# A change to a kernel

A Trainium2 kernel in raw Bass. Each change is traced through the code before it is run; then its result is given, and at the end why.

## The inputs

From the reference program:

~~~python
kernel_name = 'mk_adaln_ffn_d2_seqx_r4_cb9d26'
~~~

The reference program's inputs, by name, type and shape:

~~~text
x: float32 [4, 512, 256]
cond_8: float32 [4, 8]
L0_cond_weight: float32 [8, 256, 256]
L0_cond_mask: float32 [256, 256]
L0_cond_bias: float32 [256]
L0_ffn_router_w: float32 [8, 256]
L0_ffn_expert_weights: float32 [8, 256, 256]
L1_cond_W_base: float32 [256, 256]
L1_cond_b_base: float32 [256]
L1_cond_As: float32 [8, 16, 256]
L1_cond_Bs: float32 [8, 256, 16]
L1_ffn_gate_w: float32 [256, 8]
L1_ffn_exp_gate: float32 [8, 256, 352]
L1_ffn_exp_up: float32 [8, 256, 352]
L1_ffn_exp_down: float32 [8, 352, 256]
L1_ffn_sh_gate: float32 [2, 256, 352]
L1_ffn_sh_up: float32 [2, 256, 352]
L1_ffn_sh_down: float32 [2, 352, 256]
~~~

## The kernel

This version passes the check below. Parts that the changes do not touch are left out, as marked.

~~~python
from contextlib import ExitStack
import concourse.bass as bass
from concourse import mybir
ALU = mybir.AluOpType
ACT = mybir.ActivationFunctionType
AX = mybir.AxisListType
F32 = mybir.dt.float32
F16 = mybir.dt.float16
I32 = mybir.dt.int32
P = 128
HI, LO = 0, 1
PASSES = ((HI, HI), (LO, HI), (HI, LO))
SWB = 64.0
SH0 = SWB
SX = 8.0
SW = 64.0
SWC = 32.0
SH1 = SX * SWC
SA = 512.0
LORA_SCALE = 2.0
EPS_TOPK = 1e-6
FAR = 1e30
def build_program(nc, cond_gt, cond_er, xT, x, wc, mask, bias0, router, w0, wbase, bias1, lora_a, lora_b,
                  gate, w1, out):
    _, KT, N = xT.shape
    D = KT * P
    B = cond_er.shape[1]
    GH, _, TQ = wc.shape[1:4]
    Q = P // TQ
    E = gate.shape[2]
    S = N // B
    NT = N // P
    TPB = S // P
    PAIRS = E // 2
    PW = 2 * D
    NEXP, WE = w1.shape[1:]
    FT = 3
    F = (WE - FT * D) // (2 * KT)
    FS = [min(P, F - P * f) for f in range(FT)]
    SHARED = NEXP - E
    FLAT = NEXP * WE
    NP = NT
    PIECE = FLAT // NP
    SHARES = 8
    K_TOP = 2
    HALF = P // 2
    TILES = ((N * K_TOP + E * (HALF - 1)) // HALF + 1) // 2
    FULL = (N * K_TOP // HALF - E) // 2
    OWNERS = FULL + 2 * (TILES - FULL)
    PAD = E
    MIXED = TILES - FULL
    CYCLE = TILES // (MIXED + 1)
    TURNS = MIXED - 1
    TWO = NT // 2
    SF = SHARED * F
    REST = SF % P
    ST = SF // P + 1
    SR = [P] * (ST - 1) + [REST]
    DOWN_PASSES = [((HI, HI), (LO, HI), (HI, LO))] * (ST - 1) + [((HI, HI), (HI, LO))]
    EARLY = 3 * ST
    DOWN = {ST + 1: 0, EARLY - 1: 1, EARLY + 1: 2}
    WARM = 8
    SCALED = {EARLY + 1: (0, 1), EARLY + 3: (2,), B * ST - 1: (3,)}
    ROW = 2 * D
    DUMMY = 2 * P
    ENTRIES = K_TOP * NT
    w1_flat = w1.rearrange("p e w -> p (e w)")
    token_store = nc.dram_tensor("token_store", (N, ROW), F16).ap()
    results = nc.dram_tensor("results", (DUMMY + K_TOP * N, D), F32).ap()
    with ExitStack() as ctx:
        def sb(name, shape, dt, where=ctx):
            return where.enter_context(nc.sbuf_tensor(name, shape, dt))
        def sem(name):
            return ctx.enter_context(nc.semaphore(name))
        def flat(ap):
            return ap.rearrange("p a b -> p (a b)")
        xrow = sb("xrow", [P, NT, ROW], F16)
        own_gu = xrow[:].rearrange("p t w -> p (t w)")[:, 0:2 * KT * 2 * F].rearrange("p (a w) -> p a w", a=2)
# ... lines 79 to 93 left out
        before = sb("before", [P, P], F16)
        ones16 = sb("ones16", [P, P], F16)
        lane16 = sb("lane16", [P, P], F16)
        tile16 = sb("tile16", [P, TILES], F16)
        order16 = sb("order16", [P, ENTRIES], F16)
        lane = sb("lane", [P, 1], F32)
        dummy = sb("spare", [P, TILES], F32)
        slot_hi = sb("slot_hi", [P, ENTRIES], F32)
        slot_lo = sb("slot_lo", [P, ENTRIES], F32)
        inv = sb("inv", [P, 2, TILES], F32)
        row_f = sb("row_f", [P, TILES], F32)
        aux_f = sb("aux_f", [P, TILES], F32)
        row_in = sb("row_in", [P, TILES], I32)
        row_out = sb("row_out", [P, TILES], I32)
# ... lines 108 to 120 left out
        whole = sb("whole", [P, E], I32)
        scan = sb("scan", [P, 3, PAD + 2 * E], F32)
        base = sb("base", [P, 2, E], F32)
# ... lines 124 to 128 left out
        te = sb("te", [1, OWNERS], I32)
        te7 = sb("te7", [1, TURNS, 2 * CYCLE - 1], I32)
# ... lines 131 to 165 left out
        YW = 2 * K_TOP * TPB * D
        yg = [yg0[:]] + [w1s[:, HI, FLAT - (n + 1) * YW:FLAT - n * YW].bitcast(F32)
                         .rearrange("p (k t d) -> p k t d", k=K_TOP, t=TPB) for n in range(B - 1)]
        bank = [ctx.enter_context(nc.psum_tensor(f"bank{i}", [P, 512], F32)) for i in range(8)]
        bank16 = [b[:].bitcast(F16) for b in bank]
        names = (
# ... lines 172 to 238 left out
            "s_rcx",
            "s_rd",
            "s_ry",
            "s_w1",
# ... lines 243 to 247 left out
        sm = {n: sem(n) for n in names}
# ... lines 249 to 256 left out
        SMALL = 16 * 5
        PARTS = [slice(0, TPB), slice(TPB, NT)]
        ALL = slice(0, NT)
        block = ctx.enter_context(nc.Block())
        def w_gu(hl, k, g, f):
            full = SF - REST
            o = k * 2 * SF + (g * full + f * P if f < ST - 1 else 2 * full)
            return w1s[:, hl, o:o + (P if f < ST - 1 else 2 * REST)]
        def w_dn(hl, f):
            o = KT * 2 * SF + f * D
            return w1s[:, hl, o:o + D]
        def chunk(c, hl):
            return xs[:, c * TPB:(c + 1) * TPB, hl].rearrange("p t k n -> p k t n")
        def side(i):
            return i % 2
        def h_bank(i):
            return bank[(i + 4) % 6 if i < B * KT else 4 + i % 2]
        def turned():
            return bank[6][:, 0:2 * D].rearrange("p (t k n) -> p t k n", t=2, k=KT)
        def known(i):
            return not isinstance(i, int) or 0 <= i < TILES
        def again(i):
            return not isinstance(i, int) or i >= 2
        def mixed(i):
            return i % CYCLE == 0 and 0 < i < TILES
        def slot_tile(i):
            return FULL + i // CYCLE - 1 if mixed(i) else i - i // CYCLE
        def owner(i):
            return FULL + 2 * (i // CYCLE - 1) if mixed(i) else slot_tile(i)
        def landed(i, par):
            return i * 8 + (16 - 8 * par)
        def run_tiles(eng, step, ahead):
            for s in range(-2, 3):
                step(s, s % 2)
            pairs = (TILES - 3 - ahead) // 2
            with eng.Fori(0, pairs) as j:
                step(j * 2 + 3, 1)
                step(j * 2 + 4, 0)
            for s in range(3 + 2 * pairs, TILES + 1):
                step(s, s % 2)
        @block.sync
        def _(sp):
# ... lines 299 to 303 left out
            def load_x(c):
                sp.dma_start(x_in[c], xT[:, :, c * S:(c + 1) * S]).then_inc(s_xin[c], 16)
            def load_w0(j):
                sp.dma_start(w0_in[j], w0[:, :, j * PW:(j + 1) * PW]).then_inc(s_w0in[j], 16)
# ... lines 308 to 322 left out
            def keep(c):
                sp.wait_ge(sm["s_rows"], (c + 1) * TPB)
                sp.dma_start(token_store[c * S:(c + 1) * S, :].rearrange("(t p) w -> p t w", p=P),
                             xrow[:, c * TPB:(c + 1) * TPB]).then_inc(sm["s_tok"], 16)
# ... lines 327 to 331 left out
                    keep(i // 4 - 2)
            keep(2)
            keep(3)
            sp.wait_ge(sm["s_idx"], 1)
            sp.wait_ge(sm["s_tok"], 16 * B)
            sp.wait_ge(sm["s_pclo"], NP)
            for n in range(MIXED):
                at = nc.values_load_multi_w_load_instructions(
                    te[0:1, FULL + 2 * n + 1:FULL + 2 * n + 2], engines=(nc.sync.engine,), min_val=SHARED * WE,
                    max_val=(NEXP - 1) * WE,
                    skip_runtime_bounds_check_because="the table's entries are clamped where it is made")[1][0]
                if n:
                    sp.wait_ge(sm["s_ru"], CYCLE * n + 1)
                sp.dma_start(own_gu, w1s[:, :, bass.ds(at, KT * 2 * F)]).then_inc(sm["s_own_gu"], 16)
                if n:
                    sp.wait_ge(sm["s_rd"], CYCLE * n + 1)
                sp.dma_start(own_dn, w1s[:, :, bass.ds(at + KT * 2 * F, FT * D)]).then_inc(sm["s_own_dn"], 16)
            sp.wait_ge(s_put[0], 16 * ((TILES + 1) // 2))
            sp.wait_ge(s_put[1], 16 * (TILES // 2))
            for c in range(B):
                for k in range(K_TOP):
                    at = DUMMY + k * N + c * S
                    sp.dma_start(yg[c][:, k], results[at:at + S, :].rearrange("(t p) d -> p t d", p=P)
                                 ).then_inc(s_yg[c], 16)
            for t in range(0, NT, 2):
                sp.wait_ge(sm["s_acc"], t + 2)
                sp.wait_ge(sm["s_cmb"], t + 2)
                sp.dma_start(out[:, t:t + 2], x1[:, t:t + 2]).then_inc(sm["s_out"], 16)
            sp.wait_ge(sm["s_out"], 16 * TWO)
        @block.gpsimd
        def _(pool):
            done = [0]
            def link(ins):
                done[0] += 1
                ins.then_inc(sm["s_pool"], 1)
                pool.wait_ge(sm["s_pool"], done[0])
            link(nc.gpsimd.memset(ident[:], 0.0))
            link(nc.gpsimd.affine_select(out=ident[:], in_=ident[:], compare_op=ALU.not_equal, fill=1.0, base=0,
                                         pattern=[[-1, P]], channel_multiplier=1))
            nc.gpsimd.iota(lane16[:], [[1, P]], base=0, channel_multiplier=0, allow_small_or_imprecise_dtypes=True)
            nc.gpsimd.iota(tile16[:], [[1, TILES]], base=0, channel_multiplier=0,
                           allow_small_or_imprecise_dtypes=True)
            nc.gpsimd.iota(order16[:], [[1, ENTRIES]], base=2, channel_multiplier=0,
                           allow_small_or_imprecise_dtypes=True)
            nc.gpsimd.iota(lane[:], [[0, 1]], base=0, channel_multiplier=1, allow_small_or_imprecise_dtypes=True)
            nc.gpsimd.iota(dummy[:], [[0, TILES // 2], [P, 2]], base=0, channel_multiplier=1,
                           allow_small_or_imprecise_dtypes=True)
            nc.gpsimd.iota(rank_e[:], [[-1, E]], base=E, channel_multiplier=0, allow_small_or_imprecise_dtypes=True)
            nc.gpsimd.iota(tile_no[:, 0:FULL], [[2, FULL], [0, 2 * E]], base=0, channel_multiplier=0,
                           allow_small_or_imprecise_dtypes=True)
            nc.gpsimd.iota(tile_no[:, FULL:], [[1, OWNERS - FULL], [0, 2 * E]], base=2 * FULL, channel_multiplier=0,
                           allow_small_or_imprecise_dtypes=True)
            nc.gpsimd.memset(scan[:], 0.0)
            nc.gpsimd.memset(sel16[:], 0.0)
            link(nc.gpsimd.memset(ones16[:], 1.0))
            nc.gpsimd.affine_select(out=ident16[:], in_=ones16[:], compare_op=ALU.is_equal, fill=0.0, base=0,
                                    pattern=[[-1, P]], channel_multiplier=1)
            nc.gpsimd.affine_select(out=before[:], in_=ones16[:], compare_op=ALU.is_gt, fill=0.0, base=0,
                                    pattern=[[1, P]], channel_multiplier=-1).then_inc(sm["s_const"], 1)
            for i in range(NP):
                pool.wait_ge(sm["s_pcsc"], i + 1)
                for n in range(SHARES):
                    part = slice(n * PIECE // SHARES, (n + 1) * PIECE // SHARES)
                    at = slice(i * PIECE + part.start, i * PIECE + part.stop)
                    ins = nc.gpsimd.tensor_tensor(w1s[:, LO, at], piece[:, i % 2, part], w1s[:, HI, at], ALU.subtract)
                ins.then_inc(sm["s_pclo"], 1)
            pool.wait_ge(sm["s_tok"], 16 * B)
            pool.wait_ge(sm["s_rowid"], 1)
            def fetch(i):
                if i >= 2:
                    pool.wait_ge(sm["s_ra"], i - 1)
                pool.indirect_dma_start(rows[:, i % 2], None, token_store,
                                        bass.IndirectOffsetOnAxis(row_in[:, slot_tile(i):slot_tile(i) + 1], 0)
                                        ).then_inc(s_row[i % 2], 16)
            def put(i):
                pool.wait_ge(sm["s_ry"], i + 1)
                pool.indirect_dma_start(results,
                                        bass.IndirectOffsetOnAxis(row_out[:, slot_tile(i):slot_tile(i) + 1], 0),
                                        yb[:, i % 2], None).then_inc(s_put[i % 2], 16)
            for s in range(-4, TILES + 1):
# ... lines 412 to 415 left out
            for t in range(NT):
                c, q = t // TPB, t % TPB
                if t % TPB == 0 and c != B - 1:
                    pool.wait_ge(sm["s_acc"], (c + 1) * TPB)
                pool.wait_ge(sm["s_scaled"], t + 1)
                nc.gpsimd.tensor_tensor(x1[:, t], x1[:, t], yg[c][:, 0, q], ALU.add).then_inc(sm["s_add1"], 1)
        @block.scalar
        def _(act):
            def h_hi(layer, c):
                act.wait_ge(sm["s_bsc"], 1)
                for o in range(KT):
                    i = layer * B * KT + c * KT + o
                    act.wait_ge(sm["s_h"], i + 1)
                    nc.scalar.activation(hs[:, HI, o, c * S:(c + 1) * S], h_bank(i)[:], ACT.Identity,
                                         bias=b_sc[:, layer, o:o + 1]).then_inc(sm["s_hhi"], 1)
            def w0_hi(j):
                act.wait_ge(s_w0in[j], 16)
                nc.scalar.activation(w0s[:, HI, :, j * PW:(j + 1) * PW], w0_in[j], ACT.Copy,
                                     scale=SW).then_inc(sm["s_w0hi"], 1)
# ... lines 435 to 444 left out
            def exps(n, tiles, scale):
                act.wait_ge(sm["s_exq"], n + 1)
                nc.scalar.activation(ex[:, tiles], ex[:, tiles], ACT.Exp, scale=scale).then_inc(sm["s_exp"], 1)
# ... lines 448 to 457 left out
            def add_bias(t):
                nc.scalar.activation(x1[:, t], x1[:, t], ACT.Identity, bias=BIAS[:, t:t + 1]).then_inc(sm["s_bias"], 1)
            def tr_hi(m):
                act.wait_ge(sm["s_tr"], m + 1)
                nc.scalar.activation(xs[:, 2 * m:2 * m + 2, HI], turned(), ACT.Copy, scale=SX).then_inc(sm["s_trhi"], 1)
            def copy_rows(c, tiles=(0, TPB - 1)):
                for t in range(c * TPB + tiles[0], c * TPB + tiles[1] + 1):
                    act.wait_ge(sm["s_rt"], t + 1)
                    nc.scalar.activation(xrow[:, t], bank16[4 + t % 2][:, 0:2 * D],
                                         ACT.Copy).then_inc(sm["s_rows"], 1)
            def split_piece(i):
                act.wait_ge(s_piece[i], 16)
                nc.scalar.activation(w1s[:, HI, i * PIECE:(i + 1) * PIECE], piece[:, i % 2], ACT.Copy,
                                     scale=SW).then_inc(sm["s_pchi"], 1)
                act.wait_ge(sm["s_pchi"], i + 1)
                nc.scalar.activation(piece[:, i % 2], piece[:, i % 2], ACT.Copy, scale=SW).then_inc(sm["s_pcsc"], 1)
            def wl_hi(b):
                act.wait_ge(sm["s_wlf"], b + 1)
                nc.scalar.activation(flat(wls[:, b, HI]), wl[:, b % 2], ACT.Copy).then_inc(sm["s_wlhi"], 1)
# ... lines 477 to 500 left out
            def shared_act(i):
                c, f, p = i // ST, i % ST, side(i)
                M = SR[f]
# ... lines 504 to 520 left out
            for i in range(EARLY):
                shared_act(i)
                if i == ST + 1:
                    exps(2, ALL, 1.0 / (SH1 * SW))
            def step(s, par):
                i, q = s + 1, 1 - par
                if known(i):
                    act.wait_ge(sm["s_rg"], i + 1)
                    if again(i):
                        act.wait_ge(sm["s_rprod"], i - 1)
                    nc.scalar.activation(sil[:, q, 0:F], bank[2 * q][:, 0:F], ACT.Silu,
                                         scale=1.0 / (SH1 * SW)).then_inc(sm["s_rsil"], 1)
                    act.wait_ge(sm["s_rprod"], i + 1)
                    if again(i):
                        act.wait_ge(sm["s_rc"], i - 1)
                    nc.scalar.activation(ract[:, q, HI], prod[:, q, 0:F], ACT.Copy).then_inc(sm["s_rhi"], 1)
                i = s - 1
                if known(i):
                    act.wait_ge(sm["s_rd"], i + 1)
                    if again(i):
                        act.wait_ge(s_put[q], landed(i - 2, q))
                    nc.scalar.activation(yb[:, q], bank[6 + q][:, 0:D], ACT.Copy).then_inc(sm["s_ry"], 1)
# ... lines 543 to 554 left out
        def _(dve):
            done = [0]
            def link(ins):
                done[0] += 1
                ins.then_inc(sm["s_dve"], 1)
                dve.wait_ge(sm["s_dve"], done[0])
            def h_lo(layer, c):
                for o in range(KT):
                    i = layer * B * KT + c * KT + o
                    dve.wait_ge(sm["s_hhi"], i + 1)
                    nc.vector.scalar_tensor_tensor(hs[:, LO, o, c * S:(c + 1) * S], h_bank(i)[:],
                                                   b_sc[:, layer, o:o + 1], hs[:, HI, o, c * S:(c + 1) * S],
                                                   ALU.add, ALU.subtract).then_inc(sm["s_hlo"], 1)
            def masked(b):
                dve.wait_ge(sm["s_mixed"], b + 1)
                nc.vector.scalar_tensor_tensor(wacc[:, b], bank[b][:], SWB, mask_in[:], ALU.mult,
                                               ALU.mult).then_inc(sm["s_wacc"], 1)
            def w0_lo(j):
                dve.wait_ge(sm["s_w0hi"], j + 1)
                cols = slice(j * PW, (j + 1) * PW)
                nc.vector.scalar_tensor_tensor(w0s[:, LO, :, cols], w0_in[j], SW, w0s[:, HI, :, cols],
                                               ALU.mult, ALU.subtract).then_inc(sm["s_w0lo"], 1)
# ... lines 577 to 597 left out
            def each(a, tiles):
                return a[:, tiles].unsqueeze(2).to_broadcast([P, tiles.stop - tiles.start, E])
            def per_expert(a):
                return a.unsqueeze(1).to_broadcast([P, NT, E])
            def top(src, best, onehot, tiles):
                h = tiles.stop - tiles.start
                link(nc.vector.tensor_reduce(best[:, tiles], src, AX.X, ALU.max))
                link(nc.vector.tensor_tensor(t1[:, tiles], src, each(best, tiles), ALU.is_equal))
                link(nc.vector.tensor_tensor(t1[:, tiles], t1[:, tiles],
                                             rank_e[:].unsqueeze(1).to_broadcast([P, h, E]), ALU.mult))
                link(nc.vector.tensor_reduce(K1[:, tiles], t1[:, tiles], AX.X, ALU.max))
                link(nc.vector.tensor_tensor(onehot[:, tiles], t1[:, tiles], each(K1, tiles), ALU.is_equal))
            def largest(tiles):
                top(lg[:, tiles], M1, oh1, tiles)
                nc.vector.tensor_tensor(ex[:, tiles], lg[:, tiles], each(M1, tiles),
                                        ALU.subtract).then_inc(sm["s_exq"], 1)
            def second(tiles):
                link(nc.vector.scalar_tensor_tensor(t2[:, tiles], oh1[:, tiles], -FAR, lg[:, tiles], ALU.mult, ALU.add))
                top(t2[:, tiles], M2, oh2, tiles)
                link(nc.vector.tensor_tensor(t1[:, tiles], oh1[:, tiles], oh2[:, tiles], ALU.add))
# ... lines 618 to 632 left out
            def take_logits(layer, part, tiles):
                dve.wait_ge(sm["s_log"], 5 if layer else 2 * part + 1)
                at = bank[6 + layer][:, tiles.start * E:tiles.stop * E].rearrange("p (t e) -> p t e", e=E)
                ins = nc.vector.tensor_copy(lg[:, tiles], at)
                ins.then_inc(sm["s_lg"], 1)
                dve.wait_ge(sm["s_lg"], 2 * layer + part + 1)
# ... lines 639 to 647 left out
            def tr_lo(m):
                dve.wait_ge(sm["s_trhi"], m + 1)
                nc.vector.scalar_tensor_tensor(xs[:, 2 * m:2 * m + 2, LO], turned(), SX, xs[:, 2 * m:2 * m + 2, HI],
                                               ALU.mult, ALU.subtract).then_inc(sm["s_trlo"], 1)
            def lora_scaled(b):
                if b >= 2:
                    dve.wait_ge(sm["s_lora"], b - 1)
                nc.vector.tensor_scalar(lbw[:, b % 2], lb[:], ercol[:, b:b + 1], LORA_SCALE * SWC, ALU.mult,
                                        ALU.mult).then_inc(sm["s_lbw"], 1)
            def wl_sum(b):
                dve.wait_ge(sm["s_lora"], b + 1)
                nc.vector.scalar_tensor_tensor(wl[:, b % 2], wb_in[:], SWC, bank[7][:], ALU.mult,
                                               ALU.add).then_inc(sm["s_wlf"], 1)
                if b + 1 < B:
                    lora_scaled(b + 1)
            def wl_lo(b):
                dve.wait_ge(sm["s_wlhi"], b + 1)
                nc.vector.tensor_tensor(flat(wls[:, b, LO]), wl[:, b % 2], flat(wls[:, b, HI]),
                                        ALU.subtract).then_inc(sm["s_wllo"], 1)
# ... lines 667 to 718 left out
            def groups():
                dve.wait_ge(sm["s_rank"], 1)
                link(nc.vector.tensor_scalar(cnt[:], bank[6][:, NT * E:NT * E + E], float(HALF - 1), None, ALU.add))
                nc.vector.tensor_scalar(whole[:], cnt[:], 7, None, ALU.arith_shift_right)
                link(nc.vector.tensor_scalar(cnt[:], cnt[:], 6, None, ALU.arith_shift_right))
                nc.vector.tensor_scalar(scan[:, 0, PAD:PAD + E], whole[:], 2.0, None, ALU.mult)
                link(nc.vector.scalar_tensor_tensor(scan[:, 0, PAD + E:], whole[:], -2.0, cnt[:], ALU.mult, ALU.add))
                for a, b, d in ((0, 1, 1), (1, 2, 2), (2, 1, 4), (1, 2, 8)):
                    link(nc.vector.tensor_tensor(scan[:, b, PAD:], scan[:, a, PAD:], scan[:, a, PAD - d:PAD - d + 2 * E],
                                                 ALU.add))
            def jumps(step):
                rank = bank[6][:, 0:NT * E].rearrange("p (t e) -> p t e", t=NT)
                if step == 0:
# ... lines 732 to 737 left out
                if step == 1:
# ... lines 739 to 742 left out
                    dve.wait_ge(sm["s_ranked"], 1)
            def slots(step):
                if step == 0:
                    link(nc.vector.tensor_tensor(t1[:], oh1[:], t2[:], ALU.mult))
                    link(nc.vector.tensor_reduce(W1, t1[:], AX.X, ALU.add))
                if step == 1:
                    link(nc.vector.tensor_tensor(t1[:], oh2[:], t2[:], ALU.mult))
                    link(nc.vector.tensor_reduce(W2, t1[:], AX.X, ALU.add))
                    link(nc.vector.tensor_copy(idx[:], st[:, 7:9]))
                    link(nc.vector.tensor_scalar(idx[:], idx[:], 7, None, ALU.arith_shift_right))
                    link(nc.vector.tensor_copy(slot_hi[:], idx[:].rearrange("p k t -> p (k t)")))
                    link(nc.vector.scalar_tensor_tensor(slot_lo[:], slot_hi[:], -float(P),
                                                        st[:, 7:9].rearrange("p k t -> p (k t)"), ALU.mult, ALU.add))
            def hot_lanes(k):
                dve.wait_ge(sm["s_pclo"], NP)
                for n in range(k * ENTRIES // 8, (k + 1) * ENTRIES // 8):
                    nc.vector.tensor_scalar(hot_lo[:, n], lane16[:], slot_lo[:, n:n + 1], None, ALU.is_equal)
            def hot_tiles(step, part=0):
                n = slice(part * NT, (part + 1) * NT)
                shape = [P, NT, TILES]
                if step == 0:
                    nc.vector.tensor_tensor(hot_hi[:, n, 1], tile16[:].unsqueeze(1).to_broadcast(shape),
                                            slot_hi[:, n].unsqueeze(2).to_broadcast(shape),
                                            ALU.is_equal).then_inc(sm["s_even"], 1)
                if step == 1:
                    dve.wait_ge(sm["s_even"], 2)
                    nc.vector.tensor_scalar(hot_hi[:, :, 0], hot_hi[:, :, 1], lane[:, 0:1], None,
                                            ALU.mult).then_inc(sm["s_even"], 1)
                if step == 2:
                    dve.wait_ge(sm["s_even"], 3)
                    nc.vector.tensor_tensor(hot_hi[:, n, 1], hot_hi[:, n, 1],
                                            order16[:, n].unsqueeze(2).to_broadcast(shape),
                                            ALU.mult).then_inc(sm["s_hot"], 1)
            def slot_tokens():
                dve.wait_ge(sm["s_inv"], 1)
                nc.vector.tensor_copy(inv[:].rearrange("p a i -> p (a i)"), bank[7][:, 0:2 * TILES]
                                      ).then_inc(sm["s_taken"], 1)
                dve.wait_ge(sm["s_taken"], 1)
                link(nc.vector.scalar_tensor_tensor(row_f[:], inv[:, 1], float(P), inv[:, 0], ALU.mult, ALU.add))
                link(nc.vector.scalar_tensor_tensor(aux_f[:], inv[:, 1], 0.0, dummy[:], ALU.is_equal, ALU.mult))
                link(nc.vector.tensor_tensor(row_out[:], row_f[:], aux_f[:], ALU.add))
                link(nc.vector.tensor_scalar(aux_f[:], inv[:, 1], NT + 1.5, -float(N), ALU.is_gt, ALU.mult))
                link(nc.vector.scalar_tensor_tensor(row_f[:], row_f[:], -float(DUMMY), aux_f[:], ALU.add, ALU.add))
                nc.vector.tensor_scalar(row_in[:], row_f[:], 0.0, None, ALU.max).then_inc(sm["s_rowid"], 1)
            def tile_experts(step):
                if step == 0:
                    link(nc.vector.tensor_tensor(tile_no[:], tile_no[:],
                                                 scan[0:1, 2, PAD:].unsqueeze(1).to_broadcast([1, OWNERS, 2 * E]),
                                                 ALU.is_ge))
                    return
                if step == 1:
                    link(nc.vector.tensor_reduce(tef[:], tile_no[:], AX.X, ALU.add))
                    return
                link(nc.vector.tensor_scalar(odd[:], tef[:], E - 0.5, -float(E * WE), ALU.is_gt, ALU.mult))
                link(nc.vector.tensor_scalar(tef[:], tef[:], float(2 * E - 1), float(WE), ALU.min, ALU.mult))
                link(nc.vector.tensor_tensor(tef[:], tef[:], odd[:], ALU.add))
                link(nc.vector.tensor_scalar(te[:], tef[:], float(SHARED * WE), None, ALU.add))
                by, full = CYCLE - 1, te[:, owner(2):owner(2) + (CYCLE - 1) * (TURNS + 1)]
                full = full.rearrange("p (j n) -> p j n", n=by)
                half = te[:, FULL:FULL + 2 * MIXED].rearrange("p (j n) -> p j n", n=2)
                nc.vector.tensor_copy(te7[:, :, 0:by], full[:, 0:TURNS])
                nc.vector.tensor_copy(te7[:, :, by:CYCLE + 1], full[:, 1:TURNS + 1, 0:2])
                nc.vector.tensor_copy(te7[:, :, CYCLE + 1], half[:, 0:TURNS, 0])
                nc.vector.tensor_copy(te7[:, :, CYCLE + 2], half[:, 1:MIXED, 0]).then_inc(sm["s_idx"], 1)
            def combine(t):
                c, q = t // TPB, t % TPB
                dve.wait_ge(sm["s_add1"], t + 1)
                nc.vector.scalar_tensor_tensor(x1[:, t], yg[c][:, 1, q], W2[:, t:t + 1], x1[:, t],
                                               ALU.mult, ALU.add).then_inc(sm["s_cmb"], 1)
            def shared_dve(i, between=None):
                c, f, p = i // ST, i % ST, side(i)
                M = SR[f]
                up = bank[2 * p + 1][0:M] if f < ST - 1 else bank[2 * p][0:M]
                dve.wait_ge(sm["s_sil"], i + 1)
                if i >= 2:
# ... lines 818 to 825 left out
                dve.wait_ge(sm["s_ahi"], i + 1)
                low = acts[:, c % 2, f, LO] if f < ST - 1 else acts[REST:2 * REST, c % 2, f, HI]
                nc.vector.tensor_tensor(low, prod[0:M, p], acts[0:M, c % 2, f, HI],
                                        ALU.subtract).then_inc(sm["s_alo"], 1)
            def first_rows():
                for i in range(2):
                    dve.wait_ge(sm["s_ra"], i + 1)
                    nc.vector.tensor_copy(rT[:, i].rearrange("p a k n -> p (a k n)").bitcast(F32),
                                          bank[2 * i][:, 0:D]).then_inc(sm["s_rx"], 1)
# ... lines 835 to 855 left out
            for i in range(EARLY):
# ... lines 857 to 870 left out
                if i in DOWN:
                    accumulate(DOWN[i])
            def step(s, par):
                i, q = s - 1, 1 - par
                if known(i):
                    dve.wait_ge(sm["s_rc"], i + 1)
                    if again(i):
                        dve.wait_ge(sm["s_rd"], i - 1)
                    n = FT - 1
                    nc.vector.tensor_copy(aT[:, q, 0:n].rearrange("p f a n -> p (f a n)").bitcast(F32),
                                          bank[5][:, 0:n * P])
                    nc.vector.tensor_copy(aT[0:FS[n], q, n].rearrange("p a n -> p (a n)").bitcast(F32),
                                          bank[5][0:FS[n], n * P:FT * P]).then_inc(sm["s_rcx"], 1)
                i = s + 2
                if known(i) and again(i):
                    dve.wait_ge(sm["s_ra"], i + 1)
                    dve.wait_ge(sm["s_ru"], i - 1)
                    nc.vector.tensor_copy(rT[:, par].rearrange("p a k n -> p (a k n)").bitcast(F32),
                                          bank[4][:, 0:D]).then_inc(sm["s_rx"], 1)
                i = s + 1
                if known(i):
                    dve.wait_ge(sm["s_ru"], i + 1)
                    dve.wait_ge(sm["s_rsil"], i + 1)
                    nc.vector.scalar_tensor_tensor(prod[:, q, 0:F], bank[2 * q + 1][:, 0:F], SA / (SH1 * SW),
                                                   sil[:, q, 0:F], ALU.mult, ALU.mult).then_inc(sm["s_rprod"], 1)
                    dve.wait_ge(sm["s_rhi"], i + 1)
                    nc.vector.tensor_tensor(ract[:, q, LO], prod[:, q, 0:F], ract[:, q, HI],
                                            ALU.subtract).then_inc(sm["s_rlo"], 1)
# ... lines 899 to 915 left out
        def _(pe):
            def group(out_ap, terms, s=None):
                for i, (l, r) in enumerate(terms):
                    mm = nc.tensor.matmul(out_ap, l, r, start=(i == 0), stop=(i == len(terms) - 1))
                if s is not None:
                    mm.then_inc(sm[s], 1)
                return mm
            def pair(outs, upper, lower, s):
                for i in range(len(upper)):
                    for out_ap, terms in zip(outs, (upper, lower)):
                        l, r = terms[i]
                        mm = nc.tensor.matmul(out_ap, l, r, start=(i == 0), stop=(i == len(terms) - 1))
                mm.then_inc(sm[s], 1)
# ... lines 929 to 941 left out
            def project0(c):
                for o in range(KT):
                    i = c * KT + o
                    if i >= 6:
                        pe.wait_ge(sm["s_hlo"], i - 5)
                    group(h_bank(i)[:], [(wacc[:, c, k * D + o * P:k * D + (o + 1) * P], x_in[c][:, k])
                                         for k in range(KT)], "s_h")
            def project1(c):
                for o in range(KT):
                    i = B * KT + c * KT + o
                    pe.wait_ge(sm["s_hlo"], i - 1)
                    group(h_bank(i)[:].rearrange("p (t n) -> p t n", n=P),
                          [(wls[:, c, a, k, o * P:(o + 1) * P], xs[:, c * TPB:(c + 1) * TPB, b, k])
                           for k in range(KT) for a, b in PASSES], "s_h")
            def logits(layer, c):
                pe.wait_ge(sm["s_hlo"], (layer * B + c + 1) * KT)
                for t in range(c * TPB, (c + 1) * TPB):
                    mm = group(bank[6 + layer][:, t * E:(t + 1) * E],
                               [(hs[:, a, k, t * P:(t + 1) * P], rs[:, layer, b, k, :])
                                for k in range(KT) for a, b in PASSES])
                if c % 2 == 1 or (layer == 0 and c == 0):
                    mm.then_inc(sm["s_log"], 1)
# ... lines 964 to 971 left out
            def lora(b):
                pe.wait_ge(sm["s_lbw"], b + 1)
                if b >= 1:
                    pe.wait_ge(sm["s_wlf"], b)
                for k in range(KT):
                    mm = nc.tensor.matmul(bank[7][:, k * D:(k + 1) * D], la[:, k * P:(k + 1) * P], lbw[:, b % 2],
                                          start=True, stop=True)
                mm.then_inc(sm["s_lora"], 1)
            def transposes(m):
                pe.wait_ge(sm["s_comb"], (m + 1) * 2 * E)
                if m == 0:
                    pe.wait_ge(sm["s_bias"], 2)
                    pe.wait_ge(sm["s_lg"], 2)
                else:
                    pe.wait_ge(sm["s_trlo"], m)
                for a in range(2):
                    for k in range(KT):
                        o = (a * KT + k) * P
                        mm = nc.tensor.transpose(bank[6][:, o:o + P], x1[:, 2 * m + a, k * P:(k + 1) * P], ident[:])
                mm.then_inc(sm["s_tr"], 1)
            def token_rows(c, tiles):
                for t in range(c * TPB + tiles[0], c * TPB + tiles[1] + 1):
                    if t >= c * TPB + 2:
                        pe.wait_ge(sm["s_rows"], t - 1)
                    for a in range(2):
                        for k in range(KT):
                            o = (a * KT + k) * P
                            mm = nc.tensor.transpose(bank16[4 + t % 2][:, o:o + P], hs[:, a, k, t * P:(t + 1) * P],
                                                     ident16[:])
                    mm.then_inc(sm["s_rt"], 1)
            def layer1_input(c):
                pe.wait_ge(sm["s_trlo"], (c + 1) * TPB // 2)
                pe.wait_ge(sm["s_wllo"], c + 1)
                if c >= 1:
                    pe.wait_ge(sm["s_rows"], c * TPB)
                project1(c)
# ... lines 1008 to 1038 left out
            def first_rows(i):
                pe.wait_ge(s_row[i % 2], landed(i, i % 2))
                pe.wait_ge(sm["s_prod"], EARLY - 1 + i)
                for a in range(2):
                    for k in range(KT):
                        o = (a * KT + k) * P
                        mm = nc.tensor.transpose(bank16[2 * i][:, o:o + P], rows[:, i % 2, o:o + P], ident16[:])
                mm.then_inc(sm["s_ra"], 1)
            def down(c, parts=(range(ST),)):
                for part in parts:
                    pe.wait_ge(sm["s_alo"], c * ST + part[-1] + 1)
                    for q in range(TPB):
# ... lines 1051 to 1061 left out
                        for f in part:
                            for n, (a, b) in enumerate(DOWN_PASSES[f]):
                                mm = nc.tensor.matmul(bank[4 + q][:, 0:D],
                                                      acts[:, c % 2, f, a, q * P:(q + 1) * P], w_dn(b, f),
                                                      start=(f == 0 and n == 0), stop=(f == ST - 1 and n == 1))
                        if part[-1] == ST - 1:
                            mm.then_inc(sm["s_dn"], 1)
            def gate_up(i, between=None):
                c, f, p = i // ST, i % ST, side(i)
                if i == 0:
                    pe.wait_ge(sm["s_pclo"], -(-SHARED * WE // PIECE))
                if i >= 2:
                    pe.wait_ge(sm["s_prod"], i - 1)
                else:
                    pe.wait_ge(sm["s_comb"], NT * E - 4 + 4 * i)
                for g in range(2 if f < ST - 1 else 1):
                    if g and between is not None:
                        transposes(between)
                    mm = group(bank[2 * p + g][0:P if f < ST - 1 else 2 * REST],
                               [(w_gu(a, k, g, f), hs[:, b, k, c * S:(c + 1) * S])
                                for k in range(KT) for a, b in PASSES])
                mm.then_inc(sm["s_gu"], 1)
            def ranks():
                pe.wait_ge(sm["s_sel"], 1)
                sel = sel16[:].rearrange("p t e -> p (t e)")
                nc.tensor.matmul(bank[6][:, 0:NT * E], before[:], sel[:, NT * E:], start=True, stop=False)
                for d in range(1, NT):
                    nc.tensor.matmul(bank[6][:, 0:NT * E], ones16[:], sel[:, (NT - d) * E:(2 * NT - d) * E],
                                     start=False, stop=(d == NT - 1))
                for t in range(NT, 2 * NT):
                    mm = nc.tensor.matmul(bank[6][:, NT * E:NT * E + E], ones16[:], sel[:, t * E:(t + 1) * E],
                                          start=(t == NT), stop=(t == 2 * NT - 1))
                mm.then_inc(sm["s_rank"], 1)
            def inverse():
                pe.wait_ge(sm["s_hot"], 2)
                pe.wait_ge(sm["s_acc"], TPB)
                for n in range(ENTRIES):
                    mm = nc.tensor.matmul(bank[7][:, 0:2 * TILES], hot_lo[:, n],
                                          hot_hi[:, n].rearrange("p a i -> p (a i)"),
                                          start=(n == 0), stop=(n == ENTRIES - 1))
                mm.then_inc(sm["s_inv"], 1)
            def experts(ap):
                return nc.values_load_multi_w_load_instructions(
                    ap, engines=(nc.tensor.engine,), min_val=SHARED * WE, max_val=(NEXP - 1) * WE,
                    skip_runtime_bounds_check_because="the table's entries are clamped where it is made")[1]
            for i in range(EARLY):
                if i == EARLY - 1:
                    pe.wait_ge(sm["s_idx"], 1)
                    places = experts(te[0:1, 0:4]) + experts(te[0:1, FULL:FULL + 1])
                gate_up(i, TWO - 1 if i == 0 else None)
                if i == 1:
                    layer1_input(B - 1)
                if i == 2:
                    logits(1, B - 1)
                if i == 3:
                    token_rows(B - 1, (0, 1))
                if i == 4:
                    token_rows(B - 1, (2, 3))
                    ranks()
                if i == 13:
                    inverse()
                if i in DOWN:
                    down(DOWN[i])
            def step(s, par, down_at, gate_at, down_own=None, gate_own=None):
                q = 1 - par
                i = s + 2
                if known(i) and again(i):
                    pe.wait_ge(s_row[par], landed(i, par))
                    for a in range(2):
                        for k in range(KT):
                            o = (a * KT + k) * P
                            mm = nc.tensor.transpose(bank16[4][:, o:o + P], rows[:, par, o:o + P], ident16[:])
                    mm.then_inc(sm["s_ra"], 1)
                i = s - 1
                if known(i):
                    pe.wait_ge(sm["s_rcx"], i + 1)
                    if again(i):
                        pe.wait_ge(sm["s_ry"], i - 1)
                    if down_own is None:
                        group(bank[6 + q][:, 0:D],
                              [(aT[0:FS[f], q, f, a], w1s[0:FS[f], b, bass.ds(down_at + (KT * 2 * F + f * D), D)])
                               for f in range(FT) for a, b in PASSES], "s_rd")
                    else:
                        pe.wait_ge(sm["s_own_dn"], down_own)
                        pair((bank[6 + q][0:HALF, 0:D], bank[6 + q][HALF:P, 0:D]),
                             [(aT[0:FS[f], q, f, a, 0:HALF],
                               w1s[0:FS[f], b, bass.ds(down_at + (KT * 2 * F + f * D), D)])
                              for f in range(FT) for a, b in PASSES],
                             [(aT[0:FS[f], q, f, a, HALF:P], own_dn[0:FS[f], b, f * D:(f + 1) * D])
                              for f in range(FT) for a, b in PASSES], "s_rd")
                i = s
                if known(i):
                    pe.wait_ge(sm["s_rlo"], i + 1)
                    for f in range(FT):
                        for a in range(2):
                            o = (2 * f + a) * P
                            mm = nc.tensor.transpose(bank16[5][0:FS[f], o:o + P],
                                                     ract[:, par, a, f * P:f * P + FS[f]], ident16[:])
                    mm.then_inc(sm["s_rc"], 1)
                i = s + 2
                if known(i):
                    pe.wait_ge(sm["s_rx"], i + 1)
                    if gate_own is not None:
                        pe.wait_ge(sm["s_own_gu"], gate_own)
                    for g, done in enumerate(("s_rg", "s_ru")):
                        if gate_own is None:
                            group(bank[2 * par + g][:, 0:F],
                                  [(rT[:, par, a, k], w1s[:, b, bass.ds(gate_at + (k * 2 + g) * F, F)])
                                   for k in range(KT) for a, b in PASSES], done)
                        else:
                            pair((bank[2 * par + g][0:HALF, 0:F], bank[2 * par + g][HALF:P, 0:F]),
                                 [(rT[:, par, a, k, 0:HALF], w1s[:, b, bass.ds(gate_at + (k * 2 + g) * F, F)])
                                  for k in range(KT) for a, b in PASSES],
                                 [(rT[:, par, a, k, HALF:P], own_gu[:, b, (k * 2 + g) * F:(k * 2 + g + 1) * F])
                                  for k in range(KT) for a, b in PASSES], done)
            pe.wait_ge(sm["s_acc"], TPB + 1)
            for s in range(-2, 3):
                step(s, s % 2, places[owner(s - 1)] if s >= 1 else None, places[-1 if mixed(s + 2) else owner(s + 2)],
                     gate_own=16 if mixed(s + 2) else None)
            with pe.Fori(0, TURNS) as j:
                d0, d1, d3, g1, g2, d2, g3 = experts(te7[0:1, bass.ds(j, 1), :].rearrange("p a b -> p (a b)"))
                step(j * CYCLE + 3, 1, d0, d3)
                step(j * CYCLE + 4, 0, d1, g1)
                step(j * CYCLE + 5, 1, d2, g2, down_own=j * 16 + 16)
                step(j * CYCLE + 6, 0, d3, g3, gate_own=j * 16 + 32)
            last = slice(owner(TILES - CYCLE - 2), FULL)
            places = experts(te[0:1, last])
            low = experts(te[0:1, OWNERS - 2:OWNERS - 1])
            for s in range(3 + CYCLE * TURNS, TILES + 1):
                step(s, s % 2, low[0] if mixed(s - 1) else places[owner(s - 1) - last.start],
                     places[owner(s + 2) - last.start] if known(s + 2) else None,
                     down_own=16 * MIXED if mixed(s - 1) else None)
                if s == TILES - 2:
                    gate_up(EARLY)
            pe.wait_ge(sm["s_rcx"], TILES)
            for i in range(EARLY, B * ST):
                if i > EARLY:
                    if i == EARLY + 1:
                        pe.wait_ge(sm["s_rprod"], TILES)
                    gate_up(i)
                if i in DOWN:
                    pe.wait_ge(sm["s_ry"], TILES)
                    down(DOWN[i])
            down(B - 1, (range(ST - 2), range(ST - 2, ST)))
def kernel(x, cond_8, L0_cond_weight, L0_cond_mask, L0_cond_bias, L0_ffn_router_w, L0_ffn_expert_weights,
# ... lines 1207 to 1211 left out
    Bb, S, D = x.shape
    N, KT = Bb * S, D // P
    E, R, _ = L1_cond_As.shape
    F = L1_ffn_exp_gate.shape[2]
    TQ = 4
    def by_k(a):
        return np.ascontiguousarray(a.reshape(KT, P, -1).transpose(1, 0, 2))
    def swiglu_rows(wg, wu, wd):
        n = wg.shape[0]
        gu = np.concatenate([wg, wu], axis=2).reshape(n, KT, P, 2 * F).transpose(2, 0, 1, 3).reshape(P, n, -1)
        ft = -(-F // P)
        dn = np.zeros((n, ft * P, D), wd.dtype)
        dn[:, :F] = wd
        dn = dn.reshape(n, ft, P, D).transpose(2, 0, 1, 3).reshape(P, n, -1)
        return np.concatenate([gu, dn], axis=2)
    def side_by_side(wg, wu, wd):
        g, u = (w.transpose(1, 0, 2).reshape(D, -1) for w in (wg, wu))
        full = g.shape[1] // P * P
        gu = np.concatenate([g[:, :full], u[:, :full], u[:, full:], g[:, full:]], axis=1)
        dn = np.zeros((full + P, D), wd.dtype)
        dn[:g.shape[1]] = wd.reshape(-1, D)
        dn[g.shape[1]:] = dn[full:g.shape[1]]
        return np.concatenate([w.reshape(-1, P, w.shape[1]).transpose(1, 0, 2).reshape(P, -1)
                               for w in (gu, dn)], axis=1)
# ... lines 1236 to 1260 left out
    aps = {n: nc.dram_tensor(n, a.shape, mybir.dt.from_np(a.dtype), kind="ExternalInput").ap()
           for n, a in ins.items()}
    out = nc.dram_tensor("out", (P, N // P, D), F32, kind="ExternalOutput").ap()
# ... lines 1264 to 1267 left out
~~~

## The check

Each version is built for the chip and then run in the instruction-level simulator with its race detector on. The run must end, and the outputs must be finite and agree with the reference within bounds. A version can fail by a data race, a semaphore race, a deadlock, NaN or inf, wrong values, a read of memory that it has not written, or a refusal by the build. The simulator fills memory that was never written with NaN and refuses most reads of bytes that still belong to an earlier tile.

## Change 1, to the kernel above

~~~diff
--- before.py
+++ after.py
@@ -62,7 +62,7 @@
     WARM = 8
     SCALED = {EARLY + 1: (0, 1), EARLY + 3: (2,), B * ST - 1: (3,)}
     ROW = 2 * D
-    DUMMY = 2 * P
+    DUMMY = 3 * P
     ENTRIES = K_TOP * NT
     w1_flat = w1.rearrange("p e w -> p (e w)")
     token_store = nc.dram_tensor("token_store", (N, ROW), F16).ap()
@@ -278,11 +278,11 @@
         def again(i):
             return not isinstance(i, int) or i >= 2
         def mixed(i):
-            return i % CYCLE == 0 and 0 < i < TILES
+            return i % CYCLE == 2 and i < MIXED * CYCLE
         def slot_tile(i):
-            return FULL + i // CYCLE - 1 if mixed(i) else i - i // CYCLE
+            return FULL + i // CYCLE if mixed(i) else i - min((i + 1) // CYCLE, MIXED)
         def owner(i):
-            return FULL + 2 * (i // CYCLE - 1) if mixed(i) else slot_tile(i)
+            return FULL + 2 * (i // CYCLE) if mixed(i) else slot_tile(i)
         def landed(i, par):
             return i * 8 + (16 - 8 * par)
         def run_tiles(eng, step, ahead):
@@ -341,10 +341,10 @@
                     max_val=(NEXP - 1) * WE,
                     skip_runtime_bounds_check_because="the table's entries are clamped where it is made")[1][0]
                 if n:
-                    sp.wait_ge(sm["s_ru"], CYCLE * n + 1)
+                    sp.wait_ge(sm["s_ru"], CYCLE * n - 1)
                 sp.dma_start(own_gu, w1s[:, :, bass.ds(at, KT * 2 * F)]).then_inc(sm["s_own_gu"], 16)
                 if n:
-                    sp.wait_ge(sm["s_rd"], CYCLE * n + 1)
+                    sp.wait_ge(sm["s_rd"], CYCLE * n - 1)
                 sp.dma_start(own_dn, w1s[:, :, bass.ds(at + KT * 2 * F, FT * D)]).then_inc(sm["s_own_dn"], 16)
             sp.wait_ge(s_put[0], 16 * ((TILES + 1) // 2))
             sp.wait_ge(s_put[1], 16 * (TILES // 2))
@@ -371,10 +371,12 @@
             nc.gpsimd.iota(lane16[:], [[1, P]], base=0, channel_multiplier=0, allow_small_or_imprecise_dtypes=True)
             nc.gpsimd.iota(tile16[:], [[1, TILES]], base=0, channel_multiplier=0,
                            allow_small_or_imprecise_dtypes=True)
-            nc.gpsimd.iota(order16[:], [[1, ENTRIES]], base=2, channel_multiplier=0,
+            nc.gpsimd.iota(order16[:], [[1, ENTRIES]], base=DUMMY // P, channel_multiplier=0,
                            allow_small_or_imprecise_dtypes=True)
             nc.gpsimd.iota(lane[:], [[0, 1]], base=0, channel_multiplier=1, allow_small_or_imprecise_dtypes=True)
-            nc.gpsimd.iota(dummy[:], [[0, TILES // 2], [P, 2]], base=0, channel_multiplier=1,
+            nc.gpsimd.iota(dummy[:, 0:FULL], [[0, FULL // 2], [P, 2]], base=0, channel_multiplier=1,
+                           allow_small_or_imprecise_dtypes=True)
+            nc.gpsimd.iota(dummy[:, FULL:], [[0, MIXED]], base=2 * P, channel_multiplier=1,
                            allow_small_or_imprecise_dtypes=True)
             nc.gpsimd.iota(rank_e[:], [[-1, E]], base=E, channel_multiplier=0, allow_small_or_imprecise_dtypes=True)
             nc.gpsimd.iota(tile_no[:, 0:FULL], [[2, FULL], [0, 2 * E]], base=0, channel_multiplier=0,
@@ -781,7 +783,7 @@
                 link(nc.vector.scalar_tensor_tensor(row_f[:], inv[:, 1], float(P), inv[:, 0], ALU.mult, ALU.add))
                 link(nc.vector.scalar_tensor_tensor(aux_f[:], inv[:, 1], 0.0, dummy[:], ALU.is_equal, ALU.mult))
                 link(nc.vector.tensor_tensor(row_out[:], row_f[:], aux_f[:], ALU.add))
-                link(nc.vector.tensor_scalar(aux_f[:], inv[:, 1], NT + 1.5, -float(N), ALU.is_gt, ALU.mult))
+                link(nc.vector.tensor_scalar(aux_f[:], inv[:, 1], DUMMY // P + NT - 0.5, -float(N), ALU.is_gt, ALU.mult))
                 link(nc.vector.scalar_tensor_tensor(row_f[:], row_f[:], -float(DUMMY), aux_f[:], ALU.add, ALU.add))
                 nc.vector.tensor_scalar(row_in[:], row_f[:], 0.0, None, ALU.max).then_inc(sm["s_rowid"], 1)
             def tile_experts(step):
@@ -797,7 +799,7 @@
                 link(nc.vector.tensor_scalar(tef[:], tef[:], float(2 * E - 1), float(WE), ALU.min, ALU.mult))
                 link(nc.vector.tensor_tensor(tef[:], tef[:], odd[:], ALU.add))
                 link(nc.vector.tensor_scalar(te[:], tef[:], float(SHARED * WE), None, ALU.add))
-                by, full = CYCLE - 1, te[:, owner(2):owner(2) + (CYCLE - 1) * (TURNS + 1)]
+                by, full = CYCLE - 1, te[:, owner(3):owner(3) + (CYCLE - 1) * (TURNS + 1)]
                 full = full.rearrange("p (j n) -> p j n", n=by)
                 half = te[:, FULL:FULL + 2 * MIXED].rearrange("p (j n) -> p j n", n=2)
                 nc.vector.tensor_copy(te7[:, :, 0:by], full[:, 0:TURNS])
@@ -1105,10 +1107,10 @@
                     ap, engines=(nc.tensor.engine,), min_val=SHARED * WE, max_val=(NEXP - 1) * WE,
                     skip_runtime_bounds_check_because="the table's entries are clamped where it is made")[1]
             for i in range(EARLY):
+                gate_up(i, TWO - 1 if i == 0 else None)
                 if i == EARLY - 1:
                     pe.wait_ge(sm["s_idx"], 1)
                     places = experts(te[0:1, 0:4]) + experts(te[0:1, FULL:FULL + 1])
-                gate_up(i, TWO - 1 if i == 0 else None)
                 if i == 1:
                     layer1_input(B - 1)
                 if i == 2:
@@ -1179,12 +1181,12 @@
                 step(s, s % 2, places[owner(s - 1)] if s >= 1 else None, places[-1 if mixed(s + 2) else owner(s + 2)],
                      gate_own=16 if mixed(s + 2) else None)
             with pe.Fori(0, TURNS) as j:
-                d0, d1, d3, g1, g2, d2, g3 = experts(te7[0:1, bass.ds(j, 1), :].rearrange("p a b -> p (a b)"))
-                step(j * CYCLE + 3, 1, d0, d3)
-                step(j * CYCLE + 4, 0, d1, g1)
-                step(j * CYCLE + 5, 1, d2, g2, down_own=j * 16 + 16)
-                step(j * CYCLE + 6, 0, d3, g3, gate_own=j * 16 + 32)
-            last = slice(owner(TILES - CYCLE - 2), FULL)
+                d1, d2, d3, g2, g3, d0, g1 = experts(te7[0:1, bass.ds(j, 1), :].rearrange("p a b -> p (a b)"))
+                step(j * CYCLE + 3, 1, d0, d3, down_own=j * 16 + 16)
+                step(j * CYCLE + 4, 0, d1, g1, gate_own=j * 16 + 32)
+                step(j * CYCLE + 5, 1, d2, g2)
+                step(j * CYCLE + 6, 0, d3, g3)
+            last = slice(owner(TILES - CYCLE - 1), FULL)
             places = experts(te[0:1, last])
             low = experts(te[0:1, OWNERS - 2:OWNERS - 1])
             for s in range(3 + CYCLE * TURNS, TILES + 1):
~~~

### Trace

1. The hunks in order.
- `DUMMY` goes from 2P to 3P: size of `results`, offsets of `yg` loads, `row_in`.
- `mixed`, `slot_tile`, `owner`: mixed tiles move from `i % CYCLE == 0` to `== 2`.
- SP waits on `s_ru` and `s_rd` before reloading `own_gu` and `own_dn` go from `CYCLE*n + 1` to `CYCLE*n - 1`.
- `order16` base becomes `DUMMY // P`; `dummy` is written by two iotas.
- The second-choice threshold in `slot_tokens` changes.
- `te7` is filled from `owner(3)`.
- `gate_up(i)` moves ahead of the `s_idx` wait and the `experts` load.
- PE `Fori`: register order, `down_own` and `gate_own` move two steps; `last` changes.

2. Constants. `te7` has width `2*CYCLE-1` and seven names are unpacked, so CYCLE = 4. The four `keep` calls and `token_rows` tiles (0,1),(2,3) give B = 4, TPB = 4, NT = 16, N = 2048. `TILES // (MIXED+1) = 4` fixes E.
- E = 16: (4096+1008)//64 = 79, TILES = 40, FULL = (64-16)//2 = 24, MIXED = 16, CYCLE = 2. This disagrees.
- E = 8: (4096+504)//64 = 71, TILES = 36, FULL = 28, MIXED = 8, CYCLE = 4. This agrees.
So TURNS = 7, OWNERS = 44, ENTRIES = 32.

3. Mapping. Mixed tiles are now 2, 6, …, 30, with slot tiles 28..35 and owners 28, 30, …, 42. Full tiles: 0→0, 1→1, 3→2, 4→3, 5→4, 7→5; 29→22, 31→23, 32→24, 35→27. Every slot tile 0..35 is hit once.

4. PE prologue, s = -2..2. At s = 0 the gate is tile 2, mixed: `places[-1]` is te[28], `gate_own=16`. At s = 1 and 2 the gates are tiles 3 and 4, owners 2 and 3, inside `te[0:1, 0:4]`. Downs are tiles 0 and 1, both full. All indices resolve.

5. `te7`. `owner(3)` = 2, so `full` = te[2:26], row j = te[2+3j..4+3j]. Columns 0..2 are d1, d2, d3, the owners of tiles 4j+3, 4j+4, 4j+5. Columns 3, 4 are te[5+3j], te[6+3j], tiles 4j+7 and 4j+8. Column 5 is te[28+2j], column 6 te[30+2j].
- step 4j+3: down tile 4j+2 (mixed, d0, `down_own` 16j+16), gate tile 4j+5 (d3).
- step 4j+4: down 4j+3 (d1), gate 4j+6 (mixed, g1, `gate_own` 16j+32).
- step 4j+5: down 4j+4 (d2), gate 4j+7 (g2).
- step 4j+6: down 4j+5 (d3), gate 4j+8 (g3).
For j = 6 the gates are 29, 30, 31, 32 with te[22], te[42], te[23], te[24]. These match step 3.

6. Epilogue, s = 31..36. `last` = slice(owner(31), 28) = 23..28, five entries. At s = 31 the down is tile 30, `low` = te[42], `down_own` = 128, and SP issues eight loads, 128 in all. Gates 33..35 use owners 25..27, downs 31..35 use 23..27. All are in range.

7. SP reload waits. Load n overwrites `own_gu`, last read by mixed tile 4(n-1)+2 = 4n-2. `s_ru` rises once per tile in order, on the last matmul of the pair, so tile 4n-2 is done at 4n-1: the new wait is exact. The Trainium skill, "TensorE: Matmul & The Clock Gate", states that matmuls start and end in program order, so the `s_rg` matmuls are covered too. `s_rd >= 4n-1` does the same for `own_dn`.
Can the shared semaphore be met early? Load n+1 of `own_gu` waits for tile 4n+2's gate, which itself waited for 16(n+1). One DMA is in flight at a time.
Deadlock? For n = 1: `s_ru >= 3` comes at step 0, the `own_gu` load serves step 4, `s_rd >= 3` comes at step 3. For n = 2, SP needs `s_ru >= 7` (step 4) and serves step 8. No cycle forms.

8. Row arithmetic. `order16` = 3..34, and `row_f` = 128·order + lane = DUMMY + n·128 + p with n = k·16 + t, which matches `at = DUMMY + k*N + c*S`. The largest row is 34·128+127 = 4479, and `results` has 384+4096 = 4480 rows. The threshold is 18.5: first choices have order 3..18, second 19..34. Empty slots give `row_f` = -384, clamped to 0. Both iotas precede the `s_const` increment and cover columns 0..27 and 28..35, fp32 in SBUF on GpSimd like their neighbours.

9. Dummy rows. An empty slot scatters to `dummy[p, slot_tile]`: full slot tiles use rows 0..127 (even slot) or 128..255 (odd slot), mixed ones rows 256..383. Within one DMA the rows are unique, as the Trainium skill, "DMA: Bandwidth & Descriptors", requires; it also states that two DMAs are ordered only through the completion semaphore. Which puts are ordered? `put(i)` waits `s_ry >= i+1`, and that ACT copy waits `s_put[q] >= landed(i-2, q)`. So put(i) follows put(i-2) and, since ACT runs its waits in order, every put up to i-2. Only neighbours i-1 and i overlap.
Do neighbours share a dummy block? Mixed tiles are four apart and their block is private. Adjacent full tiles have consecutive slots: (0,1), (3,4)→2,3, (4,5)→3,4, (31..35)→23..27. Their parity differs. Tiles 1 and 3 are two apart and ordered. No dummy row is shared by overlapping puts, and real rows belong to one slot each.

10. Moved `gate_up(EARLY-1)`. It reads `w1s`, `hs` and waits on `s_prod`; it uses nothing from `te`. The `s_idx` wait still precedes the `experts` load. Did that wait protect the banks? It writes bank 2, guarded by `s_prod >= i-1`, while `groups` and `jumps` read bank 6. Could `s_idx` now block? PE raises `s_gu` earlier than before, which only removes a dependency. `down(DOWN[EARLY-1])` still follows the wait.

11. The first use of `own_gu` moves from step 2 to step 0, under `gate_own=16`. The load itself keeps its waits on `s_idx`, `s_tok`, `s_pclo`, none of which depends on a routed step. `own_gu` aliases `xrow`, drained by `s_tok >= 16*B`.

12. Fetch and put use `slot_tile(i)` with Python integers. The loop body that calls them is left out, as are the ACT and DVE tail, `jumps`, and the place of `tile_experts` in the DVE order. The printed ACT and DVE `step` functions do not depend on `mixed`. Slot numbering and `tile_no` are unchanged.

13. Weighing. Mapping, register order, waits and row offsets agree on first, middle and last trips, and no printed line yields a fault. The riskiest new access is the overwrite of `own_gu` and `own_dn` under the lowered waits, closed by `sp.wait_ge(sm["s_ru"], CYCLE * n - 1)` and its `s_rd` twin, exact for reader tile 4n-2. Next is the dummy scatter, closed by `act.wait_ge(s_put[q], landed(i - 2, q))` for puts two or more apart, and by the different dummy blocks of neighbours. The version is expected to pass.

Verdict before the run: it passes the check (chance of passing: 80 in 100).

### Result

The version passed the check. It also gave the right result on a Trainium2 chip.

## Why change 1 passed

A near version failed with a data race:

~~~text
RaceCondition: Single-core race (core 0)
WRITE(results) without proper synchronization with prior op WRITE(results) that updates s_put0 to 192, but this WRITE only waited on s_put0 >= 176. Both are SDMA packets (numbered per (queue, engine) ring, over the whole run, in the order their producers registered them): prior is packet #50 on SWDGE queue 0 (qPoolDynamic) engine 13; current is packet #52 on SWDGE queue 0 (qPoolDynamic) engine 13: same ring (engine 13), but no packet from #50 up to (not including) #52 carries DMB or WB, and a bit on the later packet itself orders nothing before it. Remedy: DMB or WB on the earlier packet (or o [cut]
[cut]
~~~

From that version to this one:

~~~diff
--- before.py
+++ after.py
@@ -63,5 +63,5 @@
     SCALED = {EARLY + 1: (0, 1), EARLY + 3: (2,), B * ST - 1: (3,)}
     ROW = 2 * D
-    DUMMY = 2 * P
+    DUMMY = 3 * P
     ENTRIES = K_TOP * NT
     w1_flat = w1.rearrange("p e w -> p (e w)")
@@ -372,8 +372,10 @@
             nc.gpsimd.iota(tile16[:], [[1, TILES]], base=0, channel_multiplier=0,
                            allow_small_or_imprecise_dtypes=True)
-            nc.gpsimd.iota(order16[:], [[1, ENTRIES]], base=2, channel_multiplier=0,
+            nc.gpsimd.iota(order16[:], [[1, ENTRIES]], base=DUMMY // P, channel_multiplier=0,
                            allow_small_or_imprecise_dtypes=True)
             nc.gpsimd.iota(lane[:], [[0, 1]], base=0, channel_multiplier=1, allow_small_or_imprecise_dtypes=True)
-            nc.gpsimd.iota(dummy[:], [[0, TILES // 2], [P, 2]], base=0, channel_multiplier=1,
+            nc.gpsimd.iota(dummy[:, 0:FULL], [[0, FULL // 2], [P, 2]], base=0, channel_multiplier=1,
+                           allow_small_or_imprecise_dtypes=True)
+            nc.gpsimd.iota(dummy[:, FULL:], [[0, MIXED]], base=2 * P, channel_multiplier=1,
                            allow_small_or_imprecise_dtypes=True)
             nc.gpsimd.iota(rank_e[:], [[-1, E]], base=E, channel_multiplier=0, allow_small_or_imprecise_dtypes=True)
@@ -782,5 +784,5 @@
                 link(nc.vector.scalar_tensor_tensor(aux_f[:], inv[:, 1], 0.0, dummy[:], ALU.is_equal, ALU.mult))
                 link(nc.vector.tensor_tensor(row_out[:], row_f[:], aux_f[:], ALU.add))
-                link(nc.vector.tensor_scalar(aux_f[:], inv[:, 1], NT + 1.5, -float(N), ALU.is_gt, ALU.mult))
+                link(nc.vector.tensor_scalar(aux_f[:], inv[:, 1], DUMMY // P + NT - 0.5, -float(N), ALU.is_gt, ALU.mult))
                 link(nc.vector.scalar_tensor_tensor(row_f[:], row_f[:], -float(DUMMY), aux_f[:], ALU.add, ALU.add))
                 nc.vector.tensor_scalar(row_in[:], row_f[:], 0.0, None, ALU.max).then_inc(sm["s_rowid"], 1)
~~~

The weak place is the scatter of empty slots in `put`. `put(i)` waits `s_ry >= i + 1`, and that ACT copy waits `act.wait_ge(s_put[q], landed(i - 2, q))`, so only puts i-1 and i overlap. The rule, from the Trainium skill, "DMA: Bandwidth & Descriptors": two DMAs, even on one ring, are ordered only by the completion semaphore. Neighbouring tiles must therefore use different dummy rows.

The near version chose the block by slot parity alone, `[[0, TILES // 2], [P, 2]]`. Under the new `slot_tile` (FULL = 28), tile 22 has slot 33 and tile 23 slot 17: both odd, rows 128..255. The message fits: the prior write raises `s_put0` to 192, the twelfth even put, tile 22; the later one waited `s_put0 >= 176`, which is `landed(20, 0)`, passed on through ACT, so it is `put(23)`: `put(24)` already follows a wait for `landed(22, 0)`, which is 192. The message names no rows.

The line that holds is `iota(dummy[:, FULL:], [[0, MIXED]], base=2 * P, ...)`: mixed tiles, four apart, own rows 256..383. `DUMMY = 3 * P` and the `order16` base shift real rows above them, and the threshold 18.5 follows that shift so that `row_in` stays right. In the earlier passing kernel the old mapping also gave each mixed tile the slot parity of the tile after it (tiles 3, 4, 5 go to slots 3, 28, 4, so tiles 4 and 5 share a block), so its protection is likely only that both held no common empty lane; not run.

The trace in hindsight. Step 9 decided it: it showed that only puts i-1 and i overlap, that adjacent full tiles have slots of opposite parity, and that mixed tiles own rows 256..383. Step 2 inferred E = 8, TILES = 36 and FULL = 28 from `te7` and the calls; the value 192 in the message is consistent with those numbers. Step 12 rested on left-out lines, the fetch and put loop and the ACT and DVE tails; the pass settles those doubts for these inputs. Step 13 ranked the lowered `s_ru` and `s_rd` waits above the scatter, while the near version failed at the scatter.

To carry over. When a change renumbers which slot a pipeline tile uses, list for each pair of indirect scatters that can be in flight together the spare rows they write, and check that those rows differ or that a completion wait separates the pair.
